# A change to a kernel

A Trainium2 kernel in raw Bass. Each change is traced through the code before it is run; then its result is given, and at the end why.

## The inputs

From the reference program:

~~~python
kernel_name = 'mk_gnn_preln_d4_gnn_r32_a3ace4'
~~~

The reference program's inputs, by name, type and shape:

~~~text
x: float32 [3125, 256]
src: int32 [53125]
dst: int32 [53125]
edge_attr_64: float32 [53125, 64]
edge_type_64: int32 [53125]
L0_gnn_eW1: float32 [576, 512]
L0_gnn_eb1: float32 [512]
L0_gnn_eW2: float32 [512, 256]
L0_gnn_eb2: float32 [256]
L0_gnn_nW1: float32 [512, 512]
L0_gnn_nb1: float32 [512]
L0_gnn_nW2: float32 [512, 256]
L0_gnn_nb2: float32 [256]
L0_gnn_ln_gamma: float32 [256]
L0_gnn_ln_beta: float32 [256]
L1_gnn_query_emb: float32 [256]
L1_gnn_Wq: float32 [256, 256]
L1_gnn_bq: float32 [256]
L1_gnn_Wk: float32 [256, 256]
L1_gnn_bk: float32 [256]
L1_gnn_Wv: float32 [256, 256]
L1_gnn_bv: float32 [256]
L1_gnn_rel_w: float32 [64, 64]
L1_gnn_Wo: float32 [256, 256]
L1_gnn_bo: float32 [256]
L1_gnn_gamma: float32 [256]
L1_gnn_beta: float32 [256]
L2_gnn_Wq: float32 [256, 256]
L2_gnn_bq: float32 [256]
L2_gnn_Wk: float32 [256, 256]
L2_gnn_bk: float32 [256]
L2_gnn_Wv: float32 [256, 256]
L2_gnn_bv: float32 [256]
L2_gnn_We: float32 [64, 256]
L2_gnn_be: float32 [256]
L2_gnn_bias: float32 [256]
L3_gnn_W: float32 [256, 256]
L3_gnn_att_src: float32 [256]
L3_gnn_att_dst: float32 [256]
L3_gnn_bias: float32 [256]
L3_gnn_W_ih: float32 [1024, 256]
L3_gnn_W_hh: float32 [1024, 256]
~~~

## The kernel

This version passes the check below. Parts that the changes do not touch are left out, as marked.

~~~python
import concourse.bass as bass
from concourse import mybir
from contextlib import ExitStack
import numpy as np
F32 = mybir.dt.float32
BF16 = mybir.dt.bfloat16
I32 = mybir.dt.int32
I16 = mybir.dt.int16
ALU = mybir.AluOpType
ACT = mybir.ActivationFunctionType
AX = mybir.AxisListType
P = 128
N_NODES = 3125
N_EDGES = 53125
D = 256
D2 = 2 * D
ED = 64
NB = -(-N_NODES // P)
NL = NB * P
QE = 4
EDGE_P = P
EDGE_C = -(-N_EDGES // EDGE_P)
N_PAD = EDGE_C * EDGE_P
SPAN = 104
COLS = 16
HERE = 4
# ... lines 27 to 30 left out
RING_0 = 4
# ... lines 32 to 39 stand in the diff
BIG = 3.0e38
# ... lines 41 to 47 left out
EROW = ED + 2
WIDE_N, WIDE_K = 4, 4
KEPT_TURNS = 14
KEPT = KEPT_TURNS * P
XROW = D + 4
STEP_ROWS = P * QE
NEAR_STEPS = 128
DUMP_ROW = (NEAR_STEPS + AQ) * STEP_ROWS
SORTED_ROWS = 2 * NEAR_STEPS * STEP_ROWS
BLANK_ROWS = DUMP_ROW // P // 8
# ... lines 58 to 61 left out
    def sb(self, name, shape, dt=F32):
        return self.ctx.enter_context(self.nc.sbuf_tensor(f"{self.name}_{name}", shape, dt))
    def ps(self, name, shape, dt=F32):
        return self.ctx.enter_context(self.nc.psum_tensor(f"{self.name}_{name}", shape, dt))
    def sem(self, name):
        s = self.nc.alloc_semaphore(f"{self.name}_{name}")
        self.sems.append(s)
        return s
# ... lines 70 to 73 left out
    def __init__(self, eng, sem, base=0):
        self.eng, self.sem, self.base, self.n = eng, sem, base, 0
# ... lines 76 to 79 left out
    def put(self, ins):
        self.n += 1
        ins.then_inc(self.sem, 1)
        return self.n
    def until(self, n):
        self.eng.wait_ge(self.sem, self.base + n)
def bc(ap, axis, shape):
    return ap.unsqueeze(axis).broadcast_to(shape)
# ... lines 88 to 92 left out
        ph = Phase(nc, ctx, "first")
        rows = ph.sb("rows", [SPAN, 2, EDGE_C // SPAN, EDGE_P], I32)
# ... lines 95 to 127 left out
                step(dve.tensor_copy(S["src_i"][:, :], ps[0][0:EDGE_P, 0:EDGE_C]))
# ... lines 129 to 139 left out
        last = pe.matmul(ps, S["to_lane"][:, :, h], spread[:, part, h, :, :].rearrange("p b v -> p (b v)"),
                         start=(part == 0 and h == 0), stop=(part == 1 and h == NB - 1))
# ... lines 142 to 144 left out
        self.i, self.S = i, S
        sb = lambda name, shape, dt=F32: ctx.enter_context(nc.sbuf_tensor(f"steps{i}_{name}", shape, dt))
# ... lines 147 to 151 left out
        self.place = sb("place", [P, P])
        self.begun = sb("begun", [NB, P])
# ... lines 154 to 160 left out
        S = self.S
# ... lines 162 to 169 left out
        S, i = self.S, self.i
# ... lines 171 to 177 left out
        step(dve.tensor_scalar(self.values[:, 2, :], S["ones"][0:NB, :], S["iota_p"][0:NB, 0:1], None, ALU.mult))
# ... lines 179 to 185 left out
        S, i, w = self.S, self.i, self.w
# ... lines 187 to 195 left out
        many, less, far = S["many"], self.less, self.far
# ... lines 197 to 217 left out
        ph = Phase(nc, ctx, "order")
# ... lines 219 to 226 left out
        many = flat[:, 6 * D * 13:6 * D * 13 + NL // 2].bitcast(I16)
# ... lines 228 to 301 left out
                step(dve.tensor_scalar(part[:, 1, :, 0], S["ones"][:, 0:NB], S["iota_p"][:, 0:1], None, ALU.mult))
# ... lines 303 to 381 left out
def rank_edges(nc, S, A, steps0, steps1):
# ... lines 383 to 386 left out
    with ExitStack() as ctx:
        ph = Phase(nc, ctx, "rank")
# ... lines 389 to 392 left out
        TILE = P * COLS // 2
        tile = lambda a, dt, rows: S["H"].rearrange("p b f -> p (b f)")[0:rows, a * TILE:(a + 2) * TILE].bitcast(dt).rearrange("p (h n c) -> p h n c", h=2, c=COLS)
# ... lines 395 to 399 left out
        above = ph.sb("above", [EDGE_P, EDGE_C])
        part_i = above[:, :].bitcast(I32)
        zeros = ph.sb("zeros", [P, EDGE_C + 1], BF16)
        place = ph.sb("place", [EDGE_P, EDGE_C])
        dump = ph.sb("dump", [EDGE_P, 1])
        deg = ph.sb("deg", [P, NB])
# ... lines 406 to 412 stand in the diff
        i0 = ph.sb("i0", [P, NB], I32)
        i1 = ph.sb("i1", [P, NB], I32)
        node_w = ph.sb("node_w", [P, NB, 2])
        node_i = ph.sb("node_i", [P, NB, 2], I32)
# ... lines 417 to 420 left out
        big2 = S["big2"].rearrange("p b f -> p (b f)")
        before = big[:, 0:NB * EVEN].bitcast(BF16).rearrange("p (h n t) -> p h n t", h=2, n=NB)
# ... lines 423 to 456 left out
        GROUPS = P // WIDE_K
# ... lines 458 to 463 stand in the diff
        s_row = [s_row0, s_row1]
        cols = lambda t: slice(t * COLS, (t + 1) * COLS)
        CH, CH1 = 19, 11
        with nc.Block() as block:
            @block.sync
            def _(sp):
# ... lines 470 to 475 left out
                with sp.Fori(0, n) as t:
                    hold(sp, s_got[0], wide_uses(t, 0) * (16 * WIDE_K))
                    at = sp.value_load(store_at[0:1, 0:1], min_val=0, max_val=KEPT)
                    for g in range(GROUPS):
                        k = g % WIDE_N
                        hold(sp, s_got[k], wide_uses(t, g) * (16 * WIDE_K))
# ... lines 482 to 487 stand in the diff
                    sp.wait_ge(s_rec1, t + 1)
# ... lines 489 to 494 left out
            def _(pool):
# ... lines 496 to 521 left out
                    hold(pool, s_kept[k], wide_uses(n, 0) * 16)
# ... lines 523 to 529 stand in the diff
                    steps0.find_pe(pe, psF, s_found)
# ... lines 531 to 605 left out
            def _(dve):
# ... lines 607 to 632 left out
# ... lines 633 to 638 stand in the diff
# ... lines 639 to 641 left out
                step(dve.tensor_scalar(part_i, S["src_i"][:, :], 7, None, ALU.logical_shift_right))
# ... lines 643 to 706 left out
                def look_up(t):
# ... lines 708 to 711 left out
                    step(dve.tensor_tensor(look, psL[t % 2][0:EDGE_P, 0:COLS * NB].rearrange("p (c n) -> p c n", n=NB),
# ... lines 713 to 721 stand in the diff
# ... lines 722 to 732 left out
# ... lines 733 to 750 stand in the diff
# ... lines 751 to 753 left out
                    turn(dve.tensor_tensor(quad[:, :], steps1.place[:, :], psF[:, 0:P], ALU.add))
# ... lines 755 to 766 left out
class RowScatter:
    def __init__(self, ph, S, A, first, groups, ring=ROW_RING):
        self.S, self.first, self.groups, self.ring = S, first, groups, ring
        self.row = ph.sb("row_out", [EDGE_P, ring, HERE, SROW])
        self.idx = ph.sb("row_idx", [EDGE_P, ring, HERE], I32)
        self.loaded = [ph.sem(f"row_loaded{k}") for k in range(ring)]
        self.stored = [ph.sem(f"row_stored_{k}") for k in range(ring)]
        self.cleared = ph.sem("rows_cleared")
        self.features = A["edge_all"][:, 0:ED].rearrange("(t p) f -> p t f", p=EDGE_P)
    def clear(self, dve):
        dve.memset(self.row[:, :, :, :], 0.0).then_inc(self.cleared, 1)
    def load_group(self, sp, k, g):
        at = bass.ds((g + self.first) * HERE, HERE)
        sp.dma_start(self.row[:, k, :, 0:ED], self.features[:, at, :]).then_inc(self.loaded[k], 16)
# ... lines 781 to 791 stand in the diff
            out=self.S["sorted_d"][:, :], out_offset=bass.IndirectOffsetOnAxis(ap=self.idx[:, k, j:j + 1], axis=0),
            in_=self.row[:, k, j, :], in_offset=None).then_inc(self.stored[k], 16)
    def some(self, pool, begin, count):
        for i in range(begin, begin + count):
            g, j = i // HERE, i % HERE
            if j == 0:
                pool.wait_ge(self.loaded[g % self.ring], (g // self.ring + 1) * 48)
            self.one(pool, g % self.ring, j)
    def finish(self, pool):
        for k in range(self.ring):
            pool.wait_ge(self.stored[k], len(range(k, self.groups, self.ring)) * HERE * 16)
def shared(nc, ctx):
    S = {}
    def sb(name, shape, dt=F32):
        S[name] = ctx.enter_context(nc.sbuf_tensor(name, shape, dt))
    def dram(name, shape, dt=F32):
        S[name] = nc.dram_tensor(name, shape, dt).ap()
# ... lines 809 to 817 left out
    sb("ones", [P, P])
# ... lines 819 to 831 left out
    sb("place_i", [EDGE_P, EDGE_C], I32)
# ... lines 833 to 845 left out
    def sb(name, shape, dt=F32):
        S[name] = ctx.enter_context(nc.sbuf_tensor(name, shape, dt))
    sb("src_i", [EDGE_P, EDGE_C], I32)
# ... lines 849 to 853 left out
    sb("many", [P, 1])
    S["to_lane"] = S["state"][:, NB * D - P * NB // 2:NB * D].bitcast(BF16).rearrange("p (n h) -> p n h", h=NB)
def uses(t, q, ring):
    return t * (AQ // ring) + (q // ring + 1)
def hold(eng, sem, value):
    eng.wait_ge(sem, value)
    eng.nop(nofuse=True)
# ... lines 861 to 863 left out
    def load(self, ap):
        self.eng.reg_load(self.reg, ap)
    def clear(self):
        self.eng.reg_mov(self.reg, 0)
    def value(self):
        return self.eng.snap(self.reg, min_val=0, max_val=NB - 1)
def rows_of(ap, n):
    return ap.rearrange("(a n) -> a n", a=1).broadcast_to([P, n])
def all_heads(ap, heads):
    return ap.rearrange("p b (h d) -> p b h d", h=heads)
def make_tables(nc, S, A, layer):
    gat = layer == 3
    L = "L3_gnn_" if gat else "L0_gnn_"
    NA = D + 2 if gat else D2
    NO = 0 if gat else D2
    ROW = XROW if gat else D2
    ROWS_OUT = 3
    tab = S[f"tab{layer}"]
    with ExitStack() as ctx:
        ph = Phase(nc, ctx, f"make{layer}")
# ... lines 884 to 899 left out
        psA = [ph.ps(f"psA{i}", [P, 512]) for i in range(2)]
        psB = [ph.ps(f"psB{i}", [P, 512]) for i in range(2)]
        psW = ph.ps("psW", [P, 512])
        s_w, s_v, s_var, s_root, s_wr, s_norm, s_h, s_T, s_hT, s_A, s_B, s_row, s_own, s_dummy, s_wT, s_lr = (
            ph.sem(n) for n in ("weights_loaded", "dve_step", "var_ready", "root_ready", "weights_ready",
                                "norm_ready", "h_ready", "h_turned", "hT_ready", "row_sums", "own_sums",
# ... lines 906 to 912 stand in the diff
            @block.sync
            def _(sp):
                def load(to, of):
                    sp.dma_start(to, of, allow_slow_non_contiguous=True).then_inc(s_w, 16)
# ... lines 917 to 1002 left out
            def _(dve):
# ... lines 1004 to 1029 left out
                for b in range(NB):
# ... lines 1031 to 1043 left out
                    if NO:
                        dve.wait_ge(s_B, b + 1)
                        dve.tensor_tensor(S["big2"][:, b, :], psB[b % 2][:, 0:NO], b_own[:, 0:NO], ALU.add).then_inc(s_own, 1)
        ph.close()
def edge_mlp(nc, S, A):
    with ExitStack() as ctx:
# ... lines 1050 to 1056 stand in the diff
        w_edge = ph.sb("w_edge", [P, D2])
# ... lines 1058 to 1060 left out
        s_rec, s_done, s_feat = ([ph.sem(f"{n}{k}") for k in range(RING_0)] for n in ("rec_loaded", "quad_done", "feat_loaded"))
        s_g = [[ph.sem(f"rows{k}_{h}") for h in range(2)] for k in range(RING_0)]
        s_dense = ph.sem("feat_dense")
        s_far = [ph.sem(f"far_feat_loaded{k}") for k in range(RING_0)]
        s_w, s_degrees, s_v, s_T, s_fT, s_x, s_xr, s_open, s_own = (ph.sem(n) for n in (
# ... lines 1066 to 1068 left out
        far = lambda eng: eng.value_load(S["far_turns"][0:1, 0:1], min_val=1, max_val=(NG_PAD - KEPT) // AQ)
# ... lines 1070 to 1074 left out
        with nc.Block() as block:
            @block.sync
            def _(sp):
                def load(t, q):
                    k = q % RING_0
                    sp.wait_ge(s_done[k], uses(t, q, RING_0))
                    sp.dma_start(rec[:, k, :], S["rec_d0"][:, bass.ds(t * AQ + q, 1), :].rearrange("p a f -> p (a f)")).then_inc(s_rec[k], 16)
# ... lines 1082 to 1189 left out
            def _(dve):
# ... lines 1191 to 1193 left out
                scattered.clear(dve)
                n = turns(dve)
                head = Carried(dve, "edge0_dve_head")
                dve.wait_ge(s_rec[0], 16)
# ... lines 1198 to 1204 stand in the diff
                            hold(dve, s_g[k][h], uses(t, q, RING_0) * 32)
                            both = ring[:, k, 2 * h:2 * h + 2, :]
# ... lines 1207 to 1223 stand in the diff
    a = {n: np.ascontiguousarray(v) for n, v in inputs.items()}
    longer = lambda v, of: np.concatenate([v, np.full((N_PAD - N_EDGES,) + v.shape[1:], of, v.dtype)])
    a["src"], a["dst"] = longer(a["src"], NO_NODE), longer(a["dst"], NO_NODE)
    ends = np.stack([a["src"], longer(a.pop("edge_type_64"), 0)], axis=1)
    a["edge_all"] = np.concatenate([longer(a.pop("edge_attr_64"), 0), ends.view(np.float32)], axis=1)
    return a
class NextTables:
    LAG = 3
    def __init__(self, ph, S, A, layer, Y, gamma, beta):
        self.S, self.A, self.layer, self.Y, self.gamma, self.beta = S, A, layer, Y, gamma, beta
        self.heads = (None, 4, 8)[layer]
        self.L = (None, "L1_gnn_", "L2_gnn_")[layer]
        self.tab = S[f"tab{layer}"]
        sb = lambda n, shape: ph.sb(f"next_{n}", shape)
# ... lines 1238 to 1249 left out
        self.ROWS_OUT = 3
        self.row = sb("row", [P, self.ROWS_OUT, D2])
        self.last_row = S["big2"][0:1, 2:6, D + P:D2]
        self.psT, self.psA, self.psB = (ph.ps(f"next_{n}", [P, 512]) for n in ("psT", "psA", "psB"))
# ... lines 1254 to 1259 left out
    def load(self, sp):
        A, L = self.A, self.L
        chunks = lambda ap: ap.rearrange("(c p) n -> p c n", p=P)
        extra = ((self.qe[:, :], A[L + "query_emb"].rearrange("(c p) -> p c", p=P)) if self.layer == 1
                 else (self.b_edge[:, :], rows_of(A[L + "be"], D)))
        for to, of in ((self.w_row[:, :, 0:D], chunks(A[L + "Wk"])), (self.w_row[:, :, D:D2], chunks(A[L + "Wv"])),
                       (self.w_own[:, :, :], chunks(A[L + "Wq"])), (self.b_row[:, 0:D], rows_of(A[L + "bk"], D)),
                       (self.b_row[:, D:D2], rows_of(A[L + "bv"], D)), (self.b_own[:, :], rows_of(A[L + "bq"], D)), extra):
            sp.dma_start(to, of, allow_slow_non_contiguous=True).then_inc(self.s_w, 16)
# ... lines 1269 to 1291 left out
        S = self.S
# ... lines 1293 to 1302 left out
        X, Y = self.S["X"][:, b, :], self.Y[:, b, :]
# ... lines 1304 to 1317 left out
        S, k = self.S, b % self.ROWS_OUT
# ... lines 1319 to 1343 left out
        to = self.hT[:, b % 2, :, :]
# ... lines 1345 to 1355 left out
    def products(self, pe, b):
# ... lines 1357 to 1361 left out
        if b:
            pe.wait_ge(self.s_own, b)
        pe.matmul(self.psB[:, 0:D], self.hT[:, b % 2, 0, :], self.w_own[:, 0, :], start=True, stop=False)
        pe.matmul(self.psB[:, 0:D], self.hT[:, b % 2, 1, :], self.w_own[:, 1, :], start=False, stop=True).then_inc(self.s_B, 1)
def update_nodes(nc, S, A):
    L = "L0_gnn_"
# ... lines 1368 to 1374 stand in the diff
        aggT = ph.sb("aggT", [P, 2, P])
        upT = ph.sb("upT", [P, 4, P])
# ... lines 1377 to 1390 stand in the diff
        ROUNDS = range(NB + N.LAG)
        with nc.Block() as block:
            @block.sync
            def _(sp):
                chunks = lambda ap: ap.rearrange("(c p) n -> p c n", p=P)
# ... lines 1396 to 1411 stand in the diff
                N.clear_dummy(pool)
                for i in ROUNDS:
                    if i < NB:
                        begin = ROWS_N * i // NB
# ... lines 1416 to 1419 left out
                N.stored(pool)
            @block.scalar
            def _(act):
                def turned(b):
# ... lines 1424 to 1432 stand in the diff
                        last = act.activation(upT[:, c, :], psU[:, c, :], ACT.Relu, bias=nb1[:, c:c + 1])
# ... lines 1434 to 1441 stand in the diff
                        act.wait_ge(N.s_wr, 1)
# ... lines 1443 to 1455 left out
            def _(pe):
                def turn(b):
# ... lines 1458 to 1463 left out
                    last.then_inc(s_T, 1)
                def aggregate(b):
                    pe.wait_ge(s_sT, b + 1)
                    if b:
# ... lines 1468 to 1475 stand in the diff
                    pe.wait_ge(s_mT, b + 1)
# ... lines 1477 to 1480 left out
                    last.then_inc(s_U, 1)
                def down(b):
                    pe.wait_ge(s_uT, b + 1)
# ... lines 1484 to 1493 stand in the diff
                    if i >= N.LAG:
                        N.turn(pe, i - N.LAG)
# ... lines 1496 to 1502 stand in the diff
                        pe.wait_ge(N.s_wr, 1)
# ... lines 1504 to 1509 left out
            @block.vector
# ... lines 1511 to 1523 stand in the diff
                        N.scales(dve, step, i - 2)
                    if i >= N.LAG:
                        N.rows(dve, step, i - N.LAG)
# ... lines 1527 to 1529 left out
def attend(nc, S, A, layer):
# ... lines 1531 to 1533 left out
    with ExitStack() as ctx:
        ph = Phase(nc, ctx, f"edge{layer}")
# ... lines 1536 to 1541 left out
        rest = ph.sb("ring", [P, RING - IN_BIG2, QE, D2])
        ring = [S["big2"].rearrange("p b f -> p (b f)")[:, k * QE * D2:(k + 1) * QE * D2].rearrange("p (s f) -> p s f", f=D2)
                for k in range(IN_BIG2)] + [rest[:, k, :, :] for k in range(RING - IN_BIG2)]
# ... lines 1545 to 1556 left out
        so_far = psS[:, 0:D]
        psX = [ph.ps(f"psX{i}", [P, 2, QE // 2, D]) for i in range(2)]
        s_rec, s_feat, s_g = ([ph.sem(f"{n}{k}") for k in range(RING)] for n in ("rec_loaded", "feat_ready", "rows_loaded"))
        s_w, s_v, s_T, s_fT, s_x, s_xr, s_cat, s_exp, s_wr, s_away, s_open, s_terms, s_acc, s_sum = (ph.sem(n) for n in (
            "weights_loaded", "dve_step", "feat_turned", "featT_ready", "keys_ready", "keys_read",
            "scores_ready", "weights_ready", "w_edge_ready", "types_compared",
            "sums_open", "terms_ready", "sum_written", "sum_ready"))
# ... lines 1564 to 1568 left out
        s_far = [ph.sem(f"far_feat_loaded{k}") for k in range(RING)] if layer == 2 else None
        CH = 7 * AQ
        PRE = 5 + (layer == 1)
        with nc.Block() as block:
            @block.sync
            def _(sp):
                def load(t, q, at):
                    k = q % RING
                    if k == RING - 1:
                        sp.wait_ge(s_acc, t * AQ + (q + 2))
                    else:
                        sp.wait_ge(s_terms, t * (2 * AQ) + (2 * q + 1))
                    sp.dma_start(rec[:, k, :], S[f"rec_d{layer - 1}"][:, bass.ds(at, 1), :].rearrange("p a f -> p (a f)")).then_inc(s_rec[k], 16)
# ... lines 1582 to 1590 stand in the diff
# ... lines 1591 to 1594 left out
                else:
                    steps_of = S["sorted_d"].rearrange("(c p r) f -> p c (r f)", p=P, r=QE)
                    m, near, begin = near_turns(sp), near_begin(sp), far_begin(sp)
                    with nc.Fori(0, m, engines=[sp.engine], hint_back_edge=True) as t:
                        for q in range(AQ):
                            load(t, q, t * AQ + q)
                            load_near(q, (t + near) * AQ + q)
# ... lines 1602 to 1608 stand in the diff
            @block.gpsimd
            def _(pool):
# ... lines 1611 to 1613 left out
                def rows(k):
# ... lines 1615 to 1628 left out
                else:
# ... lines 1630 to 1634 left out
                    with nc.Fori(0, far_turns(pool), engines=[pool.engine], hint_back_edge=True) as t:
                        for q in range(AQ):
                            if q == 0:
                                for a in range(TURNED):
# ... lines 1639 to 1645 stand in the diff
                def copy_features(t, k):
                    act.wait_ge(s_T, t * AQ + (k + 1))
                    act.activation(featT[:, k % 4, :, :], psT[k % 2][:, 0:2 * P].rearrange("p (c n) -> p c n", c=2), ACT.Copy).then_inc(s_fT, 1)
                def condense(t, q):
                    hold(act, s_feat[q % RING], uses(t, q, RING) * 16)
                    act.activation(dense[:, q % 4, :, :], feat[:, q % RING, :, 0:ED], ACT.Copy).then_inc(s_dense, 1)
# ... lines 1652 to 1833 left out
def project_out(nc, S, A):
    L, heads = "L1_gnn_", 4
    with ExitStack() as ctx:
        ph = Phase(nc, ctx, "project")
        Y = S["big2"][:, :, 0:D]
        msgT = ph.sb("msgT", [P, 2, 2, P])
        Wo = ph.sb("Wo", [P, 2, D])
        rows = ph.sb("rows", [P, 3, D])
        rl = ph.sb("rl", [P, NB, heads])
# ... lines 1843 to 1849 stand in the diff
        ROUNDS = range(NB + N.LAG)
        with nc.Block() as block:
            @block.sync
            def _(sp):
                sp.dma_start(Wo[:, :, :], A[L + "Wo"].rearrange("(c p) n -> p c n", p=P)).then_inc(s_w, 16)
                for i, (n, sem) in enumerate((("bo", s_w), ("gamma", s_w_norm), ("beta", s_w_norm))):
# ... lines 1856 to 1933 left out
                        dve.tensor_tensor(Y[:, b, :], psY[b % 2][:, 0:D], S["H"][:, b, :], ALU.add).then_inc(s_y, 1)
# ... lines 1935 to 1949 left out
def share_and_make(nc, S, A):
# ... lines 1951 to 1957 stand in the diff
# ... lines 1958 to 1965 left out
        bias = ph.sb("bias", [P, D])
# ... lines 1967 to 1981 left out
        psA = [ph.ps(f"psA{i}", [P, 512]) for i in range(2)]
# ... lines 1983 to 1990 stand in the diff
        ends = lambda b: S["state"][:, (2 * NB + 2 * b + 1) * D:(2 * NB + 2 * b + 1) * D + NA]
        score = lambda i: S["state"][:, (2 * NB + 2) * D:(4 * NB + 2) * D].rearrange("p (b f) -> p b f", f=D2)[:, :, i]
        with nc.Block() as block:
            @block.sync
            def _(sp):
                sp.dma_start(w_nat[:, :, :], A[L + "W"].rearrange("(c p) n -> p c n", p=P)).then_inc(s_w, 16)
                sp.dma_start(bias[:, :], rows_of(A["L2_gnn_bias"], D)).then_inc(s_bias, 16)
                for i, n in enumerate(("att_src", "att_dst")):
                    sp.dma_start(att[:, :, i], A[L + n].rearrange("(c p) -> p c", p=P), allow_slow_non_contiguous=True).then_inc(s_w, 16)
                sp.wait_ge(s_lr, 1)
                sp.dma_start(tab[DUMMY:DUMMY + 1, :], last_row[:, :]).then_inc(s_dummy, 16)
                sp.wait_ge(s_dummy, 16)
            @block.gpsimd
# ... lines 2004 to 2012 stand in the diff
                                            in_=row[:, b % ROWS_OUT, :], in_offset=None).then_inc(s_scat[b % ROWS_OUT], 16)
                for i in range(ROWS_OUT):
                    pool.wait_ge(s_scat[i], 16 * len(range(i, NB, ROWS_OUT)))
            @block.scalar
            def _(act):
# ... lines 2018 to 2027 left out
                for i in range(NB + 2):
# ... lines 2029 to 2031 left out
                    if 1 <= i < NB + 1:
                        b = i - 1
                        act.wait_ge(s_T, b + 1)
                        act.activation(hT[:, b % 2, :, :], psT[b % 2][:, 0:D].rearrange("p (c n) -> p c n", c=2), ACT.Copy).then_inc(s_hT, 1)
                    if i % G == 2 and i // G + 1 < NB // G:
                        find_root(i // G + 1)
                    if i >= 2:
                        b = i - 2
                        act.wait_ge(s_A, b + 1)
# ... lines 2041 to 2047 stand in the diff
# ... lines 2048 to 2050 left out
                pe.wait_ge(s_w, 48)
# ... lines 2052 to 2060 left out
                def turn(b):
                    pe.wait_ge(s_h, b + 1)
                    if b >= 2:
                        pe.wait_ge(s_hT, b - 1)
                    pe.transpose(psT[b % 2][:, 0:P], S["H"][:, b, 0:P], S["ident"][:, :])
                    pe.transpose(psT[b % 2][:, P:D], S["H"][:, b, P:D], S["ident"][:, :]).then_inc(s_T, 1)
# ... lines 2067 to 2073 stand in the diff
                pe.wait_ge(s_wr, 1)
# ... lines 2075 to 2079 left out
            def _(dve):
# ... lines 2081 to 2086 stand in the diff
                dve.nop().then_inc(s_col, 1)
                dve.wait_ge(s_all, 1)
# ... lines 2089 to 2098 stand in the diff
                def share(g):
                    acc = all_heads(S["big"][:, group(g), D:D2], heads)
                    return step.put(dve.tensor_tensor(acc, acc, bc(sc[:, group(g), :], 3, [P, G, heads, D // heads]), ALU.mult))
                def scales(g):
                    dve.wait_ge(s_root, g + 1)
                    step(dve.reciprocal(rstd[:, group(g)], root[:, group(g)]))
                    dve.scalar_tensor_tensor(shift[:, group(g)], mv[:, group(g), 0], -1.0, rstd[:, group(g)], ALU.mult, ALU.mult).then_inc(s_norm, 1)
                shared = share(0)
# ... lines 2107 to 2113 stand in the diff
                    step(last)
                    for b in range(g * G, (g + 1) * G):
                        last = dve.bn_aggr(mv[:, b, :], parts[:, b, :])
# ... lines 2117 to 2126 stand in the diff
        ph.close()
GATES = (0, 3, 2)
def gate_weights(nc, ctx, S):
    S["gate_bias"] = ctx.enter_context(nc.sbuf_tensor("gate_bias", [P, D], F32))
    S["gate_wT"] = ctx.enter_context(nc.sbuf_tensor("gate_wT", [P, 2, 3 * D], F32))
def gat_edges(nc, S, A):
    ROWS = QE + 1
    L = "L3_gnn_"
    with ExitStack() as ctx:
        ph = Phase(nc, ctx, "edge3")
        w_nat = ph.sb("w_nat", [P, 6, D])
        psW = [ph.ps(f"psW{i}", [P, 512]) for i in range(3)]
        s_w, s_wT, s_wc = (ph.sem(n) for n in ("gate_weights_loaded", "gate_weights_turned", "gate_weights_copied"))
        rec = ph.sb("rec", [P, RING, REC], I32)
        ring = S["big2"].rearrange("p b f -> p (b f)")[:, 0:RING * QE * XROW].rearrange("p (k s f) -> p k s f", k=RING, f=XROW)
# ... lines 2142 to 2264 left out
        ph = Phase(nc, ctx, "gate")
        bias, wT = S["gate_bias"], S["gate_wT"]
# ... lines 2267 to 2274 left out
        psT, psA, psB = ([ph.ps(f"{n}{i}", [P, 512]) for i in range(2)] for n in ("psT", "psA", "psB"))
        s_v, s_n, s_st, s_T, s_hT, s_A, s_g, s_c, s_t, s_res = (ph.sem(n) for n in (
            "dve_step", "normalised", "staged", "turned",
            "turned_copied", "gate_sums", "gates_ready", "cell_ready", "cell_tanh", "result_ready"))
# ... lines 2279 to 2359 left out
                    dve.scalar_tensor_tensor(res[:, b % RES, :], cell[:, b % 2, :], 0.5, S["X"][:, b, :], ALU.mult, ALU.add).then_inc(s_res, 1)
# ... lines 2361 to 2373 left out
        S = shared(nc, ctx)
# ... lines 2375 to 2405 left out
~~~

## The check

Each version is built for the chip and then run in the instruction-level simulator with its race detector on. The run must end, and the outputs must be finite and agree with the reference within bounds. A version can fail by a data race, a semaphore race, a deadlock, NaN or inf, wrong values, a read of memory that it has not written, or a refusal by the build. The simulator fills memory that was never written with NaN and refuses most reads of bytes that still belong to an earlier tile.

## Change 1, to the kernel above

~~~diff
--- before.py
+++ after.py
@@ -32,8 +32,9 @@
 AQ = 8
 RING = 8
 ROW_RING = 5
-MAKE_GROUPS, ROW_TURNS, UPDATE_GROUPS = 12, 11, 57
-PROJECT_GROUPS = EDGE_C // HERE - MAKE_GROUPS - UPDATE_GROUPS - ROW_TURNS
+RANK_GROUPS, MAKE_GROUPS, ROW_TURNS, UPDATE_GROUPS = 9, 12, 11, 48
+PROJECT_GROUPS = EDGE_C // HERE - RANK_GROUPS - MAKE_GROUPS - UPDATE_GROUPS - ROW_TURNS
+RANK_COLS = -(-RANK_GROUPS * HERE // COLS) * COLS
 TURNS_MIN = -(-(-(-N_EDGES // (QE * P))) // AQ)
 NG_PAD = -(-(STEPS_MAX + AQ + P) // P) * P
 DUMMY = NL
@@ -406,7 +407,7 @@
         tot = ph.sb("tot", [P, NB])
         cum = ph.sb("cum", [P, NB])
         first = ph.sb("first", [P, NB])
-        begins = ph.sb("begins", [P, NB, NB])
+        begins = S["H"].rearrange("p b f -> p (b f)")[:, 5 * TILE:5 * TILE + NB * NB].rearrange("p (a b) -> p a b", b=NB)
         lane_b = ph.sb("lane_b", [P, NB], BF16)
         no_far = ph.sb("no_far", [P, 1])
         w0 = ph.sb("w0", [P, NB])
@@ -458,6 +459,8 @@
         wide_uses = lambda t, g: t * (GROUPS // WIDE_N) + (g // WIDE_N + 1)
         s_x, s_spread, s_by_lane, s_lanes, s_turned, s_most, s_at = (ph.sem(n) for n in (
             "x_loaded", "nodes_spread", "lanes_summed", "columns_ready", "columns_turned", "most_ready", "begins_ready"))
+        scattered = RowScatter(ph, S, A, 0, RANK_GROUPS, 3)
+        s_placed = ph.sem("first_places_ready")
         s_n1, s_apart, s_begins = (ph.sem(n) for n in ("source_turns_ready", "begins_apart", "begins_spread"))
         s_hot1, s_found1, s_rec1, s_st1, s_made1 = (ph.sem(n) for n in (
             "source_blocks", "source_values", "sources_ready", "sources_stored", "source_step"))
@@ -482,6 +485,8 @@
                         sp.dma_start(S["feat_d"][:, bass.ds(at + g * WIDE_K, WIDE_K), :], wide[:, k, :, :]).then_inc(s_kept[k], 16)
                     sp.wait_ge(s_rec, t + 1)
                     sp.dma_start(S["rec_d0"][:, bass.ds(t * P, P), :], rec[:, :, :]).then_inc(s_st, 16)
+                sp.wait_ge(s_placed, 1)
+                scattered.load(sp)
                 hold(sp, s_n1, 1)
                 m = steps1.turns(sp)
                 with sp.Fori(0, m) as t:
@@ -523,7 +528,9 @@
                 for b in range(NB):
                     pool.indirect_dma_start(out=S["X"][:, b, :], out_offset=None, in_=A["x"][:, :],
                                             in_offset=bass.IndirectOffsetOnAxis(ap=S["x_row"][:, b:b + 1], axis=0)).then_inc(s_x, 16)
+                scattered.some(pool, 0, RANK_GROUPS * HERE)
                 pool.wait_ge(s_x, 16 * NB)
+                scattered.finish(pool)
             @block.tensor
             def _(pe):
                 def find0():
@@ -633,6 +640,7 @@
                 def one_hot_hi(t):
                     return dve.tensor_tensor(oh_hi[:, t % 2, :, :], number[0:EDGE_P, 0:NB, :], bc(shi[:, t, :], 1, [EDGE_P, NB, COLS]), ALU.is_equal)
                 begin0(step)
+                scattered.clear(dve)
                 step(dve.tensor_copy(src_h[:, :, :], folded(S["src_i"][:, :])))
                 step(dve.tensor_scalar(part_i, S["src_i"][:, :], P - 1, None, ALU.bitwise_and))
                 step(dve.tensor_copy(slo[:, :, :], folded(part_i)))
@@ -713,9 +721,23 @@
                                            oh_hi[:, t % 2, :, :].rearrange("p n c -> p c n"), ALU.mult))
                     dve.nop().then_inc(s_lk, 1)
                     step(dve.tensor_reduce(place[:, cols(t)], look, AX.X, ALU.add))
+                def find_places(own):
+                    to, near, far = S["place_i"][:, own], place[:, own].bitcast(I32), S["src_i"][:, own]
+                    step(dve.tensor_tensor(to, place[:, own], above[:, own], ALU.add))
+                    step(dve.tensor_scalar(near, to, P - 1, 2, ALU.bitwise_and, ALU.logical_shift_left))
+                    step(dve.tensor_scalar(far, to, 7, QE - 1, ALU.logical_shift_right, ALU.bitwise_and))
+                    step(dve.tensor_tensor(near, near, far, ALU.bitwise_or))
+                    step(dve.tensor_scalar(far, to, 9, 9, ALU.logical_shift_right, ALU.logical_shift_left))
+                    step(dve.tensor_tensor(near, near, far, ALU.bitwise_or))
+                    step(dve.tensor_scalar(far, to, 7, None, ALU.logical_shift_right))
+                    step(dve.tensor_scalar(near, near, no_far[:, 0:1], None, ALU.mult))
+                    step(dve.tensor_scalar(far, far, many[:, 0:1], None, ALU.mult))
+                    step(dve.tensor_tensor(to, near, far, ALU.add))
                 low(0)
                 for t in range(MAKE_AT):
                     look_up(t)
+                find_places(slice(0, RANK_COLS))
+                dve.nop().then_inc(s_placed, 1)
                 dve.wait_ge(s_iota, 1)
                 n = steps0.turns(dve)
                 with dve.Fori(0, n) as t:
@@ -733,18 +755,8 @@
                     assert turn.n == CH, turn.n
                 for t in range(MAKE_AT, TURNS):
                     look_up(t)
-                to, near, far = S["place_i"][:, :], place[:, :].bitcast(I32), S["src_i"][:, :]
+                find_places(slice(RANK_COLS, EDGE_C))
                 last_col = S["place_i"][:, EDGE_C - 1:EDGE_C]
-                step(dve.tensor_tensor(to, place[:, :], above[:, :], ALU.add))
-                step(dve.tensor_scalar(near, to, P - 1, 2, ALU.bitwise_and, ALU.logical_shift_left))
-                step(dve.tensor_scalar(far, to, 7, QE - 1, ALU.logical_shift_right, ALU.bitwise_and))
-                step(dve.tensor_tensor(near, near, far, ALU.bitwise_or))
-                step(dve.tensor_scalar(far, to, 9, 9, ALU.logical_shift_right, ALU.logical_shift_left))
-                step(dve.tensor_tensor(near, near, far, ALU.bitwise_or))
-                step(dve.tensor_scalar(far, to, 7, None, ALU.logical_shift_right))
-                step(dve.tensor_scalar(near, near, no_far[:, 0:1], None, ALU.mult))
-                step(dve.tensor_scalar(far, far, many[:, 0:1], None, ALU.mult))
-                step(dve.tensor_tensor(to, near, far, ALU.add))
                 step(dve.tensor_tensor(last_col, last_col, dump[:, :], ALU.add))
                 m = steps1.turns(dve)
                 with dve.Fori(0, m) as t:
@@ -781,11 +793,16 @@
         sp.dma_start(self.row[:, k, :, ED].bitcast(I32), self.S["dst_i"][:, at], allow_slow_non_contiguous=True).then_inc(self.loaded[k], 16)
         sp.dma_start(self.idx[:, k, :], self.S["place_i"][:, at]).then_inc(self.loaded[k], 16)
     def load(self, sp):
+        self.load_first(sp)
+        self.load_more(sp)
+    def load_first(self, sp):
         sp.wait_ge(self.cleared, 1)
-        for g in range(self.groups):
+        for g in range(self.ring):
+            self.load_group(sp, g, g)
+    def load_more(self, sp):
+        for g in range(self.ring, self.groups):
             k = g % self.ring
-            if g >= self.ring:
-                sp.wait_ge(self.stored[k], g // self.ring * (16 * HERE))
+            sp.wait_ge(self.stored[k], g // self.ring * (16 * HERE))
             self.load_group(sp, k, g)
     def one(self, pool, k, j):
         pool.indirect_dma_start(
@@ -906,7 +923,7 @@
                                 "row_ready", "own_ready", "dummy_stored", "w_turned", "dummy_ready"))
         s_scat = [ph.sem(f"row_stored{i}") for i in range(ROWS_OUT)]
         n_loads = 3
-        ROWS_AT, ROWS_N = 0, 0 if gat else MAKE_GROUPS
+        ROWS_AT, ROWS_N = RANK_GROUPS, 0 if gat else MAKE_GROUPS
         ROWS_FIRST = 8
         scattered = RowScatter(ph, S, A, ROWS_AT, ROWS_N) if ROWS_N else None
         with nc.Block() as block:
@@ -1050,7 +1067,7 @@
         ph = Phase(nc, ctx, "edge0")
         rec = ph.sb("rec", [P, RING_0, REC], I32)
         feat = ph.sb("feat", [P, RING_0, QE, EROW])
-        scattered = RowScatter(ph, S, A, MAKE_GROUPS, ROW_TURNS, 1)
+        scattered = RowScatter(ph, S, A, RANK_GROUPS + MAKE_GROUPS, ROW_TURNS, 1)
         dense = ph.sb("dense", [P, 2, QE, ED])
         featT = ph.sb("featT", [P, 2, 2, P])
         ring = ph.sb("ring", [P, RING_0, QE, D2])
@@ -1198,7 +1215,7 @@
                 head.load(rec[0:1, 0, R_BLOCK:R_BLOCK + 1])
                 with nc.Fori(0, n, engines=[dve.engine], hint_back_edge=True) as t:
                     step = Chain(dve, s_v, t * CH)
-                    b_next = head.value()
+                    b_next, summed = head.value(), 0
                     for q in range(AQ):
                         k, b = q % RING_0, b_next
                         for h in range(2):
@@ -1207,17 +1224,24 @@
                             dve.wait_ge(s_x, t * (2 * AQ) + (2 * q + h + 1))
                             dve.tensor_tensor(both, psX[:, 2 * h:2 * h + 2, :], both, ALU.add).then_inc(s_xr, 1)
                             if h == 0 and q:
+                                step.until(summed)
                                 dve.nop().then_inc(s_done[(q - 1) % RING_0], 1)
                             if h and q < AQ - 1:
                                 b_next = block_of(dve, t, q + 1)
                             elif h:
                                 hold(dve, s_rec[0], uses(t, AQ, RING_0) * 16)
                                 head.load(rec[0:1, 0, R_BLOCK:R_BLOCK + 1])
+                            if h:
+                                step.until(summed)
+                                dve.nop(nofuse=True)
                             dve.wait_ge(s_xr, t * (2 * AQ) + (2 * q + h + 3))
                             for s in (2 * h, 2 * h + 1):
                                 to = blk(S["big"], b) if s == QE - 1 else psS[:, :]
                                 so_far = psS[:, :] if s else blk(S["big"], b)
-                                step(dve.scalar_tensor_tensor(to, ring[:, k, s, :], 0.0, so_far, ALU.max, ALU.add))
+                                if s % 2:
+                                    step.until(summed)
+                                summed = step.put(dve.scalar_tensor_tensor(to, ring[:, k, s, :], 0.0, so_far, ALU.max, ALU.add))
+                    step.until(summed)
                     dve.nop().then_inc(s_done[k], 1)
         ph.close()
 def laid_out(inputs):
@@ -1368,7 +1392,7 @@
     with ExitStack() as ctx:
         ph = Phase(nc, ctx, "update")
         ROWS_N = UPDATE_GROUPS * HERE
-        scattered = RowScatter(ph, S, A, MAKE_GROUPS + ROW_TURNS, UPDATE_GROUPS, 2)
+        scattered = RowScatter(ph, S, A, RANK_GROUPS + MAKE_GROUPS + ROW_TURNS, UPDATE_GROUPS, 2)
         Y = S["big2"][:, :, 0:D]
         sumsT = ph.sb("sumsT", [P, 4, P])
         hT = ph.sb("hT", [P, 2, 2, P])
@@ -1377,14 +1401,15 @@
         eW2 = ph.sb("eW2", [P, 4, D])
         nW1 = ph.sb("nW1", [P, 4, D2])
         nW2 = ph.sb("nW2", [P, 4, D])
-        eb2 = S["big2"][0:1, 0:2, D + P:D2]
+        eb2 = ph.sb("eb2", [P, 2])
         nb1 = ph.sb("nb1", [P, 4])
         rows = ph.sb("rows", [P, 3, D])
-        deg_row = S["big2"][0:1, :, D:D + P]
+        degrees = S["big2"][:, :, D:D + P]
         psR = ph.ps("psR", [P, 4, P])
         psU = ph.ps("psU", [P, 4, P])
         psH, psM, psY = (ph.ps(n, [P, 512]) for n in ("psH", "psM", "psY"))
         N = NextTables(ph, S, A, 1, Y, rows[:, 1, :], rows[:, 2, :])
+        s_agg = ph.sem("degrees_loaded")
         s_w, s_w_up, s_w_down, s_w_norm, s_v, s_T, s_sT, s_hT, s_M, s_mT, s_U, s_uT, s_Y, s_y = (
             ph.sem(n) for n in ("weights_loaded", "up_loaded", "down_loaded", "norm_loaded", "dve_step", "turned", "sums_copied", "h_copied", "agg_sums",
                                 "agg_copied", "up_sums", "up_ready", "down_sums", "y_ready"))
@@ -1396,16 +1421,17 @@
                 def load(to, of, sem):
                     sp.dma_start(to, of, allow_slow_non_contiguous=True).then_inc(sem, 16)
                 load(eW2[:, :, :], chunks(A[L + "eW2"]), s_w)
-                load(eb2, A[L + "eb2"].rearrange("(a f n) -> a f n", a=1, n=P), s_w)
-                load(deg_row, S["deg_d"].rearrange("(a b n) -> a b n", a=1, n=P), s_w)
+                load(eb2[:, :], A[L + "eb2"].rearrange("(f p) -> p f", p=P), s_agg)
+                load(degrees, rows_of(S["deg_d"], NL).rearrange("p (b n) -> p b n", n=P), s_agg)
+                scattered.load_first(sp)
                 load(nW1[:, :, :], chunks(A[L + "nW1"]), s_w_up)
                 load(nb1[:, :], A[L + "nb1"].rearrange("(c p) -> p c", p=P), s_w_up)
                 load(nW2[:, :, :], chunks(A[L + "nW2"]), s_w_down)
-                load(rows[:, 0, :], rows_of(A[L + "nb2"], D), s_w_down)
+                load(rows[:, 0, :], rows_of(A[L + "nb2"], D), s_w_norm)
                 load(rows[:, 1, :], rows_of(A[L + "ln_gamma"], D), s_w_norm)
                 load(rows[:, 2, :], rows_of(A[L + "ln_beta"], D), s_w_norm)
                 N.load(sp)
-                scattered.load(sp)
+                scattered.load_more(sp)
                 N.store_dummy(sp)
             @block.gpsimd
             def _(pool):
@@ -1424,9 +1450,6 @@
                     act.wait_ge(s_T, b + 1)
                     act.activation(sumsT[:, :, :], psR[:, :, :], ACT.Copy).then_inc(s_sT, 1)
                     act.activation(hT[:, b % 2, :, :], psH[:, 0:D].rearrange("p (c n) -> p c n", c=2), ACT.Copy).then_inc(s_hT, 1)
-                def aggregate(b):
-                    act.wait_ge(s_M, b + 1)
-                    act.activation(aggT[:, :, :], psM[:, 0:D].rearrange("p (c n) -> p c n", c=2), ACT.Copy).then_inc(s_mT, 1)
                 def up(b):
                     act.wait_ge(s_U, b + 1)
                     for c in range(4):
@@ -1434,8 +1457,6 @@
                     last.then_inc(s_uT, 1)
                 turned(0)
                 for i in ROUNDS:
-                    if i < NB:
-                        aggregate(i)
                     if 2 <= i < NB + 2:
                         N.find_x_root(act, i - 2)
                     if i == N.LAG:
@@ -1468,8 +1489,7 @@
                         pe.wait_ge(s_mT, b)
                     for f in range(2):
                         for c in range(4):
-                            pe.matmul(psM[:, f * P:(f + 1) * P], eW2[:, c, f * P:(f + 1) * P], sumsT[:, c, :], start=(c == 0), stop=False)
-                        last = pe.matmul(psM[:, f * P:(f + 1) * P], eb2[:, f, :], deg_row[:, b, :], start=False, stop=True)
+                            last = pe.matmul(psM[:, f * P:(f + 1) * P], eW2[:, c, f * P:(f + 1) * P], sumsT[:, c, :], start=(c == 0), stop=(c == 3))
                     last.then_inc(s_M, 1)
                 def up(b):
                     pe.wait_ge(s_hT, b + 1)
@@ -1484,10 +1504,10 @@
                     if b:
                         pe.wait_ge(s_y, b)
                     for c in range(4):
-                        pe.matmul(psY[:, 0:D], upT[:, c, :], nW2[:, c, :], start=(c == 0), stop=False)
-                    pe.matmul(psY[:, 0:D], S["ones"][0:1, :], rows[0:1, 0, :], start=False, stop=True).then_inc(s_Y, 1)
+                        last = pe.matmul(psY[:, 0:D], upT[:, c, :], nW2[:, c, :], start=(c == 0), stop=(c == 3))
+                    last.then_inc(s_Y, 1)
                 turn(0)
-                pe.wait_ge(s_w, 48)
+                pe.wait_ge(s_w, 16)
                 for i in ROUNDS:
                     if i < NB:
                         aggregate(i)
@@ -1496,7 +1516,7 @@
                     if i + 1 < NB:
                         turn(i + 1)
                     if i == 1:
-                        pe.wait_ge(s_w_down, 32)
+                        pe.wait_ge(s_w_down, 16)
                     if 1 <= i < NB + 1:
                         down(i - 1)
                     if i == N.LAG:
@@ -1511,13 +1531,30 @@
             def _(dve):
                 scattered.clear(dve)
                 step = Chain(dve, s_v)
+                def aggregate(b):
+                    dve.wait_ge(s_M, b + 1)
+                    if b:
+                        dve.wait_ge(s_U, b)
+                    for f in range(2):
+                        last = dve.scalar_tensor_tensor(aggT[:, f, :], degrees[:, b, :], eb2[:, f:f + 1], psM[:, f * P:(f + 1) * P], ALU.mult, ALU.add)
+                    last.then_inc(s_mT, 1)
+                def residual(b):
+                    return step.put(dve.tensor_tensor(Y[:, b, :], S["H"][:, b, :], rows[:, 0, :], ALU.add))
+                dve.wait_ge(s_agg, 32)
+                aggregate(0)
                 N.prepare(dve, step)
-                dve.wait_ge(s_w_norm, 32)
+                dve.wait_ge(s_w_norm, 48)
+                begun = residual(0)
                 for i in ROUNDS:
+                    if 1 <= i < NB:
+                        aggregate(i)
                     if 1 <= i < NB + 1:
                         b = i - 1
                         dve.wait_ge(s_Y, b + 1)
-                        dve.tensor_tensor(Y[:, b, :], psY[:, 0:D], S["H"][:, b, :], ALU.add).then_inc(s_y, 1)
+                        step.until(begun)
+                        dve.tensor_tensor(Y[:, b, :], psY[:, 0:D], Y[:, b, :], ALU.add).then_inc(s_y, 1)
+                        if i < NB:
+                            begun = residual(i)
                         dve.wait_ge(s_y, b + 1)
                         N.y_stats(dve, step, b)
                     if 2 <= i < NB + 2:
@@ -1582,9 +1619,6 @@
                 def load_near(q, at):
                     sp.dma_start(feat[:, q % RING, :, :].rearrange("p s f -> p (s f)"),
                                  steps_of[:, bass.ds(at, 1), :].rearrange("p a f -> p (a f)")).then_inc(s_feat[q % RING], 16)
-                def pass_on(t, q):
-                    hold(sp, s_far[q % RING], uses(t, q, RING) * 16)
-                    sp.nop().then_inc(s_feat[q % RING], 16)
                 n = turns(sp)
                 if layer == 1:
                     with nc.Fori(0, n, engines=[sp.engine], hint_back_edge=True) as t:
@@ -1602,7 +1636,6 @@
                     with nc.Fori(0, far_turns(sp), engines=[sp.engine], hint_back_edge=True) as t:
                         for q in range(AQ):
                             load(t + m, q, (t + begin) * AQ + q)
-                            pass_on(t, q)
                     for q in range(AHEAD):
                         load(n, q, q)
                         load_near(q, q)
@@ -1639,7 +1672,8 @@
                                     far_features(t, t + m, a)
                             if q + TURNED < AQ:
                                 far_features(t, t + m, q + TURNED)
-                            hold(pool, s_feat[q % RING], uses(t + m, q, RING) * 16)
+                            hold(pool, s_far[q % RING], uses(t, q, RING) * 16)
+                            pool.nop().then_inc(s_feat[q % RING], 16)
                             rows(q % RING)
             @block.scalar
             def _(act):
@@ -1843,7 +1877,7 @@
         psT = [ph.ps(f"psT{i}", [P, 512]) for i in range(2)]
         psY = [ph.ps(f"psY{i}", [P, 512]) for i in range(2)]
         ROWS_N = PROJECT_GROUPS * HERE
-        scattered = RowScatter(ph, S, A, MAKE_GROUPS + UPDATE_GROUPS + ROW_TURNS, PROJECT_GROUPS)
+        scattered = RowScatter(ph, S, A, RANK_GROUPS + MAKE_GROUPS + UPDATE_GROUPS + ROW_TURNS, PROJECT_GROUPS)
         N = NextTables(ph, S, A, 2, Y, rows[:, 1, :], rows[:, 2, :])
         s_w, s_w_norm, s_v, s_n, s_T, s_mT, s_Y, s_y = (ph.sem(n) for n in (
             "weights_loaded", "norm_loaded", "dve_step", "normalised", "turned", "turned_copied", "out_sums", "y_ready"))
@@ -1951,7 +1985,8 @@
     heads, L = 8, "L3_gnn_"
     G = 5
     NA = D + 2
-    ROWS_OUT = 3
+    ROWS_OUT = 6
+    LATE = 15
     tab = S["tab3"]
     with ExitStack() as ctx:
         ph = Phase(nc, ctx, "share")
@@ -1983,8 +2018,8 @@
         s_bias, s_w, s_v, s_mx, s_mt, s_col, s_all, s_d, s_e, s_l, s_z, s_wT, s_wr = (ph.sem(n) for n in (
             "bias_loaded", "weights_loaded", "dve_step", "max_ready", "max_turned", "col_ready", "max_spread", "diff_ready",
             "exp_ready", "sum_ready", "sum_spread", "w_turned", "weights_ready"))
-        s_zero, s_xb, s_var, s_root, s_norm, s_h, s_T, s_hT, s_A, s_row, s_own, s_lr, s_dummy = (ph.sem(n) for n in (
-            "rows_cleared", "bias_added", "var_ready", "root_ready", "norm_ready", "h_ready", "h_turned", "hT_ready",
+        s_zero, s_late, s_var, s_root, s_norm, s_h, s_T, s_hT, s_A, s_row, s_own, s_lr, s_dummy = (ph.sem(n) for n in (
+            "rows_cleared", "late_own_ready", "var_ready", "root_ready", "norm_ready", "h_ready", "h_turned", "hT_ready",
             "row_sums", "row_ready", "own_ready", "dummy_ready", "dummy_stored"))
         s_scat = [ph.sem(f"row_stored{i}") for i in range(ROWS_OUT)]
         group = lambda g: slice(g * G, (g + 1) * G)
@@ -2004,9 +2039,6 @@
             def _(pool):
                 pool.memset(last_row[:, :], 0.0).then_inc(s_lr, 1)
                 pool.memset(row[:, :, :], 0.0).then_inc(s_zero, 1)
-                pool.wait_ge(s_bias, 16)
-                for b in range(NB):
-                    pool.tensor_tensor(S["X"][:, b, :], S["X"][:, b, :], bias[:, :], ALU.add).then_inc(s_xb, 1)
                 for b in range(NB):
                     pool.wait_ge(s_row, b + 1)
                     pool.indirect_dma_start(out=tab[:, :], out_offset=bass.IndirectOffsetOnAxis(ap=S["lane_i"][:, b, 0:1], axis=0),
@@ -2041,7 +2073,8 @@
                         if b >= ROWS_OUT:
                             act.wait_ge(s_scat[b % ROWS_OUT], 16 * (b // ROWS_OUT))
                         act.activation(row[:, b % ROWS_OUT, 0:D + 1], psA[b % 2][:, 0:D + 1], ACT.Copy).then_inc(s_row, 1)
-                        act.activation(ends(b), psA[b % 2][:, 0:NA], ACT.Copy).then_inc(s_own, 1)
+                        if b < LATE:
+                            act.activation(ends(b), psA[b % 2][:, 0:NA], ACT.Copy).then_inc(s_own, 1)
             @block.tensor
             def _(pe):
                 pe.wait_ge(s_mx, 1)
@@ -2067,7 +2100,11 @@
                 def products(b):
                     pe.wait_ge(s_hT, b + 1)
                     if b >= 2:
-                        pe.wait_ge(s_own, b - 1)
+                        pe.wait_ge(s_row, b - 1)
+                        if b - 2 < LATE:
+                            pe.wait_ge(s_own, b - 1)
+                        else:
+                            pe.wait_ge(s_late, b - 1 - LATE)
                     pe.matmul(psA[b % 2][:, 0:NA], hT[:, b % 2, 0, :], w_row[:, 0, :], start=True, stop=False)
                     pe.matmul(psA[b % 2][:, 0:NA], hT[:, b % 2, 1, :], w_row[:, 1, :], start=False, stop=True).then_inc(s_A, 1)
                 turn(0)
@@ -2081,6 +2118,9 @@
                 step = Chain(dve, s_v)
                 step(dve.tensor_reduce(mx[:, :], S["m"][:, :, 0:heads].rearrange("p b h -> p h b"), AX.X, ALU.max))
                 dve.nop().then_inc(s_mx, 1)
+                def add_bias(g):
+                    X = S["X"][:, group(g), :]
+                    return step.put(dve.tensor_tensor(X, X, bc(bias[:, :], 1, [P, G, D]), ALU.add))
                 dve.wait_ge(s_mt, 1)
                 step(dve.tensor_reduce(mcol[:, :], psC[0:heads, 0:P], AX.X, ALU.max))
                 step(dve.tensor_scalar(mcols[:, :], S["ones"][0:heads, :], mcol[:, 0:1], None, ALU.mult))
@@ -2089,10 +2129,14 @@
                 step(dve.tensor_copy(mall[:, :], psC[:, P:P + heads]))
                 step(dve.tensor_tensor(sc[:, :, :], S["m"][:, :, 0:heads], bc(mall[:, :], 1, [P, NB, heads]), ALU.subtract))
                 dve.nop().then_inc(s_d, 1)
+                dve.wait_ge(s_bias, 16)
+                add_bias(0)
+                add_bias(1)
                 dve.wait_ge(s_e, 1)
                 step(dve.tensor_tensor(ls[:, :, :], S["l"][:, :, 0:heads], sc[:, :, :], ALU.mult))
                 step(dve.tensor_reduce(lsum[:, :], ls[:, :, :].rearrange("p b h -> p h b"), AX.X, ALU.add))
                 dve.nop().then_inc(s_l, 1)
+                add_bias(2)
                 dve.wait_ge(s_z, 1)
                 step(dve.reciprocal(rz[:, :], psC[:, 2 * P:2 * P + heads]))
                 step(dve.tensor_tensor(sc[:, :, :], sc[:, :, :], bc(rz[:, :], 1, [P, NB, heads]), ALU.mult))
@@ -2107,7 +2151,6 @@
                 for g in range(NB // G):
                     X = S["X"][:, group(g), :]
                     step.until(shared)
-                    dve.wait_ge(s_xb, (g + 1) * G)
                     step(dve.tensor_tensor(X, X, S["big"][:, group(g), D:D2], ALU.add))
                     for b in range(g * G, (g + 1) * G):
                         last = dve.bn_stats(parts[:, b, :], S["X"][:, b, :])
@@ -2117,10 +2160,16 @@
                     step(last)
                     dve.tensor_scalar(mv[:, group(g), 1], mv[:, group(g), 1], EPS, None, ALU.add).then_inc(s_var, 1)
                     if g + 1 < NB // G:
+                        if g + 1 > 2:
+                            add_bias(g + 1)
                         shared = share(g + 1)
                     scales(g)
                 step(dve.memset(S["l"][:, :, :], 1.0))
-                dve.wait_ge(s_own, NB)
+                for b in range(LATE, NB):
+                    dve.wait_ge(s_row, b + 1)
+                    dve.tensor_copy(ends(b), psA[b % 2][:, 0:NA]).then_inc(s_late, 1)
+                dve.wait_ge(s_late, NB - LATE)
+                dve.wait_ge(s_own, LATE)
                 step(dve.tensor_copy(S["adst"][:, :], score(1)))
                 step(dve.tensor_tensor(term[:, :], score(0), score(1), ALU.add))
                 step(dve.scalar_tensor_tensor(S["m"][:, :, 0], term[:, :], 0.2, term[:, :], ALU.mult, ALU.max))
~~~

### Trace

1. Hunks in order.
- Constants: RANK_GROUPS=9, UPDATE_GROUPS 57→48, new RANK_COLS.
- rank: `begins` moves into `S["H"]`. A RowScatter (3 slots) and `s_placed` are added. sp loads it, pool scatters it and dve clears it. `find_places` is split in two.
- RowScatter: `load` is split into `load_first` and `load_more`.
- make, edge0, update, project: the first group shifts by 9.
- edge0 dve: waits on `s_v` become lazy.
- update: `eb2` becomes [P,2]. `degrees` lies in big2[:, :, D:D+P]. The aggregate copy moves from act to dve, and nb2 moves from a matmul to `residual`. Semaphores `s_agg`, `s_w`, `s_w_down` and `s_w_norm` change.
- attend: `pass_on` moves from sp to pool.
- share: ROWS_OUT becomes 6, the bias add goes to dve, and late `ends` copies go to dve with `s_late`.

2. Partition of groups. EDGE_C = ceil(53125/128) = 416, so there are 104 groups. 9+12+11+48 = 80 leaves project 24, as 12+11+57 = 80 did. Starts are 0, 9, 21, 32 and 80: contiguous. RANK_COLS = -(-36//16)*16 = 48, and 36 columns are loaded. Padding edges start at 53125 = 415*128+5, so only column 415 needs `dump`, and that lies in the second slice.

3. RowScatter in rank. Cleared once, then groups 0..2 load without a stored wait. Group 3 waits stored[0] ≥ 64 (4 scatters of 16), and group 8 waits stored[2] ≥ 128. Pool waits loaded ≥ 48, 96, 144. `finish` waits 3*4*16 = 192 per slot. Could sp and pool block each other? sp waits `s_placed`, which dve raises before its steps0 loop; the load sits after sp's steps0 loop and pool's `some` after its x gathers. Nothing printed before them needs sp's source stores. The rings of the other printed constructors (5, 2, 1) do not exceed their group counts.

4. First `find_places`. It reads place[:, 0:48], written if MAKE_AT ≥ 3, plus `above`, `no_far` and `many`. It overwrites src_i[:, 0:48] earlier than before. The writers of `above`, `no_far` and `many`, and any later reader of src_i, are in left-out lines. DMA reads place_i columns 0..35 while dve later writes columns 48..415: disjoint. Each `step` is the chained form, so the nop raising `s_placed` follows the last result. Whether sorted_d is blanked in this same phase is also left out.

5. `begins`. TILE = 1024, so the view is 5120..5744 of H's 6400. It fits. A clash with a `tile(a, ...)` would need a of 4 or 5, and those calls are left out. Space: 625*4 = 2500 B go and about 3.2 KB come, a small growth.

6. edge0 chain. At t, q=0, h=0: s=0 is put and s=1 waits for it. At h=1: `until(summed)`, then s=2, then s=3 waits for s=2. At q=1, h=0: `until(summed)` precedes both the `s_done` increment and s=0's read of big. The end of a turn waits before the last `s_done`. Does `both` overwrite a half still being read? It writes the other half or slot. Each turn still puts 8*4 = 32 increments, the same contribution to CH. Every psS dependency has its wait.

7. update, arithmetic. Formerly psM[f,n] gained eb2[f]*deg[n]. Now `degrees*eb2 + psM` gives the same on partition p. Operands are one SBUF tensor, one PSUM tensor and a [P,1] pointer: the Trainium skill's PSUM page allows at most one PSUM tensor input for VectorE. `degrees` takes columns 256..383, Y 0..255, and `last_row` 384..511, so they are disjoint. `s_agg` totals 32, `s_w` 16, `s_w_down` 16, `s_w_norm` 48; the printed waits match. Y becomes H+nb2, then psY is added after `until(begun)`.

8. update, removed act waits. Act's aggregate waited s_M ≥ b+1, which protected sumsT from turned(b+1). Is that lost? turned(b+1) waits s_T ≥ b+2, and PE issues turn(b+1) after aggregate(b). The Trainium skill's TensorE page says matmuls start and complete in program order, so sumsT is already read. For aggT, dve waits s_U ≥ b, hence up(b-1) has read it. For psM, PE waits s_mT ≥ b.

9. update, cycles. Dve round i begins with s_M ≥ i+1 and s_U ≥ i. PE round i-1 needs down(i-2) with s_y ≥ i-2, given in dve round i-2, and products(i-4), whose s_own ≥ i-4 comes from rows(i-5) in dve round i-2. At i=4: rows(0) in dve round 3 needs PE round 3 only. Nothing needs dve round i too early. `load_first` waits only for the dve clear, dve's first instruction.

10. attend. Pool now waits s_far[k] ≥ (t+1)*16 and adds 16 to s_feat[k], as sp did. Can sp's closing `load_near` increments mix with pool's? `load(n, q, q)` first waits on `s_terms` or `s_acc` of the previous use, which itself followed pool's increment. At the near→far change, the far gather must wait for the slot to be free; that wait is left out, but it already guarded feat.

11. share, bias. add_bias(0), (1) are covered by the next `step`, (2) by the reciprocal's. (3) and (4) are put ahead of share(3) and share(4), and `until(shared)` covers them. NB//G = 5, each group once. Pool no longer touches X.

12. share, late copies. s_own reaches 15. products(16) waits s_own ≥ 15, products(17) waits s_late ≥ 1, products(24) waits s_late ≥ 8. Does dve reach its late loop in time? It needs the fifth root, which act finds at i=17 (17%5 = 2), before row b=15. Act at i=17 needs s_T ≥ 17, i.e. turn(16), which comes before products(17). So dve leaves the loop and copies b=15 once s_row ≥ 16. Act's read of that bank is over by then, and act returns to it only after products(17), so no bank is shared at one time. The final waits are s_late 10 and s_own 15. ROWS_OUT=6: act waits s_scat ≥ 16*(b//6), matching pool.

13. Forecast. No printed line yields a fault. The riskiest new access is the early scatter in rank with its early places; `s_placed` and the disjoint columns 0..35 against 48..415 close the visible part. What remains is unseen: blanking of sorted_d, the tile offsets in H, and the writers of `many` and `no_far`. A pass is expected, with a data race in rank as the main alternative.

Verdict before the run: it passes the check (chance of passing: 77 in 100).

### Result

The version passed the check. It also gave the right result on a Trainium2 chip.

## Why change 1 passed

A near version failed with a data race:

~~~text
PsumBankConflict: PSUM bank conflict (core 0): DVE READ(share_psA1) and the earlier Activation READ(share_psA1) both use PSUM bank 6, partitions 0-31, and nothing orders them: the earlier instruction is Activation instruction #2492 and engine DVE is only synchronized with Activation instructions through #2491.
Prior Instruction I-19129 : ACT Activation wait:S[share_row_stored3]>=32 out=[dt.float32@share_row_set+780:[[1560, 128], [1, 257]]] in=[dt.float32@share_psA1_set:[[512, 128], [1, 257]], 0, 1, 0] func=ActivationFunctionType.Copy  update:S[share_row_ready]++1
[cut]
~~~

From that version to this one:

~~~diff
--- before.py
+++ after.py
@@ -2167,5 +2167,5 @@
                 step(dve.memset(S["l"][:, :, :], 1.0))
                 for b in range(LATE, NB):
-                    dve.wait_ge(s_A, b + 1)
+                    dve.wait_ge(s_row, b + 1)
                     dve.tensor_copy(ends(b), psA[b % 2][:, 0:NA]).then_inc(s_late, 1)
                 dve.wait_ge(s_late, NB - LATE)
~~~

The easiest place to break is the new late copy in share. `dve.tensor_copy(ends(b), psA[b % 2][:, 0:NA])` reads a PSUM bank that the ScalarE copy into `row` also reads, both after the same matmul. `dve.wait_ge(s_row, b + 1)` keeps it right: `s_row` rises when that ScalarE read completes. ScalarE returns to the bank only after `products(b + 2)`, and that waits for `s_late`.

The near version waited for `s_A`, which shows only that the matmul is done, so both engines may read at once. Its message names the ScalarE instruction I-19129, with `wait:S[share_row_stored3]>=32` and 257 columns of `share_psA1`. From `b % ROWS_OUT` = 3 and `16 * (b // ROWS_OUT)` = 32, b is 15, the first late block. The DVE instruction has no id in the message; it is likely the late copy of block 15. DVE was ordered only through ScalarE #2491, one short of #2492.

The message states the rule, and the Trainium skill's PSUM page agrees: two engines on one bank and quadrant collide, even when both only read. On a chip that is an error status and mostly wrong data; the near version was not run there.

The trace in hindsight. The forecast was right. Step 12 decides it: "copies b=15 once s_row ≥ 16", with the ScalarE read over by then. Its counts hold: `products(17)` needs `s_late` ≥ 1, `products(24)` needs 8. Step 13 ranked the rank scatter as riskiest instead; no run shown bears that out.

Two details are false. Step 1 says the first group of project shifts by 9. It was 12 + 57 + 11 = 80 and is 9 + 12 + 48 + 11 = 80, so only make, edge0 and update shift; step 2 gives the right start, 80. Step 5 says a clash with a tile needs "a of 4 or 5". A tile at 5 would end at 7 * 1024 = 7168, past H's 6400, so among tiles at whole numbers only one at 4 (4096 to 6144) can clash.

Steps 4, 5, 9 and 10 rested partly on left-out lines: writers of `many` and `no_far`, blanking of `sorted_d`, the `tile` calls, the place of `N.products`, the far gather's slot wait. The pass leaves no fault found there by the simulator, and the chip run gave the right result.

To carry over. When a second engine starts to read a PSUM bank that another engine reads after the same matmul, check that its wait is on the other reader's completion, not on the matmul's, and that the next matmul into the bank waits for both readers.
